# A change to a kernel

A Trainium2 kernel in raw Bass. Each change is traced through the code before it is run; then its result is given, and at the end why.

## The inputs

The reference program's inputs, by name, type and shape:

~~~text
L0_attn_hidden_states: float32 [4, 1024, 128]
L0_attn_w_q: float32 [1024, 128]
L0_attn_w_k: float32 [256, 128]
L0_attn_w_v: float32 [256, 128]
L0_attn_w_o: float32 [128, 1024]
L0_attn_w_kgen: float32 [3, 128]
L0_attn_b_kgen: float32 [3]
L0_attn_w_conv: float32 [128, 1, 3]
L0_attn_b_conv: float32 [128]
L0_ffn_Wr: float32 [128, 8]
L0_ffn_br: float32 [8]
L0_ffn_W1: float32 [8, 128, 512]
L0_ffn_b1: float32 [8, 512]
L0_ffn_W2: float32 [8, 512, 128]
L0_ffn_b2: float32 [8, 128]
L1_attn_Wqkv: float32 [1536, 128]
L1_attn_Wo: float32 [128, 512]
L1_ffn_router_w: float32 [128, 16]
L1_ffn_router_b: float32 [16]
L1_ffn_w1: float32 [16, 128, 256]
L1_ffn_b1: float32 [16, 256]
L1_ffn_w2: float32 [16, 256, 128]
L1_ffn_b2: float32 [16, 128]
~~~

## The kernel

This version passes the check below. Parts that the changes do not touch are left out, as marked.

~~~python
from contextlib import ExitStack
import numpy as np
import concourse.bass as bass
from concourse import mybir
F32, BF16, F16, U32 = (mybir.dt.float32, mybir.dt.bfloat16, mybir.dt.float16, mybir.dt.uint32)
ALU = mybir.AluOpType
ACT = mybir.ActivationFunctionType
AX = mybir.AxisListType.X
P = 128
BANK = 512
START = 1
EPS = 1e-5
def gated_layers(nc, x_in, w_q, w_k, w_v, w_o, w_kgen, b_kgen, w_conv, b_conv,
                 wr0, br0, w1_0, b1_0, w2_0, b2_0, w_qkv, w_o1, wr1, br1, w1_1, b1_1, w2_1, b2_1,
                 pos_t, out):
    B, S, C = x_in.shape
    D = 64
    NH = w_q.shape[0] // D
    NKV = w_k.shape[0] // D
    REP = NH // NKV
    T = S // P
    NT = B * T
    HALF = T // 2
    NCH = S // D
    OC = 2 * (D + 1)
    NS = 18
    E0, F0 = wr0.shape[1], w1_0.shape[2]
    E1, F1 = wr1.shape[1], w1_1.shape[2]
# ... lines 29 to 34 stand in the diff
        col[name] = n
        n += w.shape[0] * w.shape[1] // C
    WCOLS = n
    ctx = ExitStack()
    with ctx:
        def sb(name, shape, dt=F32):
            return ctx.enter_context(nc.sbuf_tensor(name, shape, dt))
        def sem(name):
            return ctx.enter_context(nc.semaphore(name))
        ps = ctx.enter_context(nc.psum_tensor("ps", [P, 8, BANK], F32))
        x_sb = sb("x_sb", [P, NT, C])
        xnt = sb("xnt", [P, B, S + 2])
        big1 = sb("big1", [P, 2, 8, BANK])
        big2 = sb("big2", [P, T, NH * D])
        wt = sb("wt", [P, WCOLS])
# ... lines 50 to 68 stand in the diff
        total = sb("total", [P, NH, T])
        tinv = sb("tinv", [P, NH, T])
# ... lines 71 to 88 left out
        w2e = sb("w2e", [P, F0 // P, C])
        b1e = sb("b1e", [P, F0 // P])
# ... lines 91 to 98 stand in the diff
        zinv1 = sb("zinv1", [P, T])
        wr1_sb = sb("wr1_sb", [P, E1])
# ... lines 101 to 107 left out
        def named(*names):
            return [sem(name) for name in names]
# ... lines 110 to 112 left out
        ident_ready, pool_step, consts_ready, spread_ready, zeros_ready = named(
# ... lines 114 to 121 left out
        wk_ready, k_psum, k_hi, k_ready, v_psum, v_ready, wq_ready, q_psum, q_hi, q_ready = named(
            "wk_ready", "k_psum", "k_hi", "k_ready", "v_psum", "v_ready", "wq_ready", "q_psum", "q_hi",
# ... lines 124 to 131 stand in the diff
        logits_psum, shifted, r_exp, share_ready, st_psum1, e_ready1 = named(
            "logits_psum", "shifted", "r_exp", "share_ready", "st_psum1", "e_ready1")
        ct_psum, ct_ready, b2_psum, b2_ready, experts_loaded = named(
            "ct_psum", "ct_ready", "b2_psum", "b2_ready", "experts_loaded")
        up_psum, up_ready, down_psum, acc_ready, gate1_ready, pos_loaded, ones_ready, masks_ready = named(
            "up_psum", "up_ready", "down_psum", "acc_ready", "gate1_ready", "pos_loaded", "ones_ready",
            "masks_ready")
        h1_ready, v1_psum, v1_ready, w1_ready, qk_psum, qkf_ready, qk_hi, qk_ready = named(
            "h1_ready", "v1_psum", "v1_ready", "w1_ready", "qk_psum", "qkf_ready", "qk_hi", "qk_ready")
        s1_psum, s1_max, mhi1_ready, m1_ready, mt1_psum, mt1_ready, pv1_psum, inv1_ready, att1_ready = named(
# ... lines 142 to 145 left out
        flat1 = big1[:].rearrange("p a b c -> p (a b c)")
# ... lines 147 to 149 left out
        gate1 = flat2[:, 0:NT * C].rearrange("p (t c) -> p t c", c=C)
        att1 = flat2[:, NT * C:NT * C + T * NH1 * D].rearrange("p (t f) -> p t f", t=T)
# ... lines 152 to 157 stand in the diff
        xn = big1[:].rearrange("p a b c -> p (a b c)")[:, 0:NT * C].rearrange("p (t c) -> p t c", c=C)
# ... lines 159 to 165 stand in the diff
        def wide(ap, n):
            shape = list(ap.shape) + [n]
            return ap.unsqueeze(len(ap.shape)).to_broadcast(shape)
        def places(ap):
            return ap.rearrange("p (a b) -> p a b", a=3)
        def chain(signal, ins, eng, tally):
            tally[0] += 1
            ins.then_inc(signal, 1)
            eng.wait_ge(signal, tally[0])
# ... lines 175 to 192 left out
        def _(sp):
# ... lines 194 to 196 left out
            for name, w in names:
                dst = wraw[:, col[name]:col[name] + w.shape[0] * w.shape[1] // C]
# ... lines 199 to 201 left out
                else:
                    sp.dma_start(dst, w).then_inc(weights_loaded, 16)
# ... lines 204 to 210 left out
            sp.dma_start(pos2[0:D, :], pos_t).then_inc(pos_loaded, 16)
            sp.dma_start(pos2[D:P, :], pos_t).then_inc(pos_loaded, 16)
            sp.dma_start(wr1_sb[:], wr1).then_inc(pos_loaded, 16)
            sp.dma_start(br1_sb[:], br1.rearrange("(a e) -> a e", a=1).to_broadcast([P, E1])).then_inc(pos_loaded, 16)
# ... lines 215 to 237 left out
        def _(pool):
            step = [0]
            chain(pool_step, nc.gpsimd.memset(ident[:], 0.0), pool, step)
            nc.gpsimd.affine_select(out=ident[:], in_=ident[:], compare_op=ALU.not_equal, fill=1.0, base=0,
                                    pattern=[[-1, P]], channel_multiplier=1).then_inc(ident_ready, 1)
            nc.gpsimd.memset(xnt[:, :, 0:1], 0.0)
            nc.gpsimd.memset(xnt[:, :, S + 1:S + 2], 0.0)
            nc.gpsimd.memset(third[:], 1.0 / 3.0)
            nc.gpsimd.memset(ones_row[:], 1.0).then_inc(consts_ready, 1)
# ... lines 247 to 254 stand in the diff
                                    pattern=[[-1, P]], channel_multiplier=1)
            nc.gpsimd.affine_select(out=mask_kq[:], in_=mask_kq[:], compare_op=ALU.is_ge, fill=MASKED, base=0,
                                    pattern=[[1, P]], channel_multiplier=-1)
            chain(pool_step, nc.gpsimd.memset(carry[:], 1.0), pool, step)
            nc.gpsimd.memset(carry[:, :, 0:1], 0.0).then_inc(masks_ready, 1)
            pool.nop().then_inc(chunks_summed, 2)
            pool.wait_ge(w_copied, WCOLS // BANK)
            for kv in range(NKV):
# ... lines 263 to 271 left out
            with pool.Fori(0, B) as b:
                pool.wait_ge(q_psum, START + b * NH)
                stage_wq(b * NH, 0, 0, 0)
                stage_wq(b * NH + 1, 0, 1, 1)
                def head(H, g, j, left):
                    if left >= 2:
                        pool.wait_ge(q_psum, START + H + 1)
                        stage_wq(H + 2, g, j + 2, j % 2)
# ... lines 280 to 294 stand in the diff
                    pool.nop(nofuse=True)
                    for i, dst in enumerate((wq_dup[p][:], wk_dup[:, p, :])):
                        src = wt[:, bass.ds(col["qkv"] + h * 3 * D + i * D, D)]
                        nc.gpsimd.tensor_copy(dst[:, 0:D], src)
                        last = nc.gpsimd.tensor_copy(dst[:, D:P], src)
                    last.then_inc(w1_ready, 1)
                pool.wait_ge(qk_psum, START + b * NH1 * 2)
                stage_qk(b * NH1, 0, 0)
# ... lines 303 to 309 left out
        def _(act):
            for started in (g_ready, mt_ready, mt1_ready):
                act.nop().then_inc(started, START)
            def norm_act(L):
# ... lines 314 to 321 left out
                for u in range(B * W1B):
                    act.wait_ge(xt_psum, L * B * W1B + u + 1)
                    nc.scalar.copy(xnt[:, u // W1B, bass.ds(1 + u % W1B * BANK, BANK)], ps[:, u % 2, :]).then_inc(xt_copied, 1)
            norm_act(0)
            for u in range(WCOLS // BANK):
                act.wait_ge(w_psum, u + 1)
                nc.scalar.copy(wt[:, u * BANK:(u + 1) * BANK], ps[:, 2 + u % 2, :]).then_inc(w_copied, 1)
# ... lines 329 to 331 left out
            act.wait_ge(zeros_ready, 1)
# ... lines 333 to 344 stand in the diff
                        u = H * 16 + half * 8 + blk
# ... lines 346 to 353 stand in the diff
                    act.wait_ge(f1_psum, b * 8 + u + 1)
                    nc.scalar.activation(hmid[:, f, half * BANK:(half + 1) * BANK], ps[:, u % 2, :], ACT.Relu,
                                         bias=b1e[:, f:f + 1]).then_inc(f1_ready, 1)
                act.wait_ge(prod_ready, START + b * T)
                for t in range(T):
                    act.wait_ge(f2_psum, b * T + t + 1)
                    nc.scalar.activation(g_cur[:, t, :], ps[:, 2 + t % 2, 0:C], ACT.Silu).then_inc(g_ready, 1)
# ... lines 361 to 367 stand in the diff
                    nc.scalar.copy(vbd[0:D, :, t, 0:D], v_ps[0:D])
# ... lines 369 to 384 stand in the diff
                each_head(act, b, head)
                for t in range(T):
# ... lines 387 to 390 left out
                    nc.scalar.copy(att_t[t % 2][:].rearrange("p a b -> p (a b)"), a_ps).then_inc(at_ready, 1)
            norm_act(1)
            act.wait_ge(shifted, 1)
            nc.scalar.activation(rt[1], rt[0], ACT.Exp).then_inc(r_exp, 1)
            for u in range(NT // 4):
                act.wait_ge(ct_psum, u + 1)
                nc.scalar.copy(att_t[u % 2][0:E1, 0:4, :].rearrange("p a b -> p (a b)"), ps[0:E1, u % 2, :]).then_inc(ct_ready, 1)
                act.wait_ge(b2_psum, u + 1)
                nc.scalar.copy(gate1[:, 4 * u:4 * u + 4, :].rearrange("p a b -> p (a b)"), ps[:, 2 + u % 2, :]).then_inc(b2_ready, 1)
# ... lines 400 to 406 left out
            act.wait_ge(acc_ready, START + NT // 4 * E1 * 4)
            nc.scalar.activation(gate1, gate1, ACT.Silu).then_inc(gate1_ready, 1)
            with act.Fori(0, B) as b:
                for t in range(T):
                    act.wait_ge(v1_psum, b * T + t + 1)
                    nc.scalar.copy(v1[:, :, t, 0:D], ps[:, 4 + t % 2, :].rearrange("p (h d) -> p h d", d=D)).then_inc(v1_ready, 1)
# ... lines 413 to 424 stand in the diff
                        u = H * NU + unit_index(half, blk)
                        act.wait_ge(st_psum1, u + 1)
# ... lines 427 to 446 stand in the diff
                each_head1(act, b, head1)
                for t in range(T):
# ... lines 449 to 451 left out
                    nc.scalar.copy(att_t[t % 2][:, 0:4, :].rearrange("p a b -> p (a b)"), ps[:, t % 2, :]).then_inc(at1_ready, 1)
# ... lines 453 to 467 stand in the diff
                bs = lambda b: slice(b * T, (b + 1) * T)
                for b in range(B):
                    if L == 0:
                        dve.wait_ge(x_loaded[b], 16)
                    do(nc.vector.tensor_reduce(stat[:, 0, bs(b)], x_sb[:, bs(b), :], AX, ALU.add))
                    do(nc.vector.tensor_scalar(stat[:, 1, bs(b)], stat[:, 0, bs(b)], 1.0 / C, None, ALU.mult))
                    nc.vector.tensor_tensor(xn[:, bs(b), :], x_sb[:, bs(b), :], wide(stat[:, 1, bs(b)], C),
                                            ALU.subtract).then_inc(centered, 1)
                for b in range(B):
                    dve.wait_ge(squared, L * B + b + 1)
                    do(nc.vector.tensor_reduce(stat[:, 0, bs(b)], sq[:, bs(b), :], AX, ALU.add))
                    nc.vector.tensor_scalar(stat[:, 2, bs(b)], stat[:, 0, bs(b)], 1.0 / C, EPS, ALU.mult,
                                            ALU.add).then_inc(var_ready, 1)
                for b in range(B):
# ... lines 482 to 484 left out
                    nc.vector.tensor_tensor(xn[:, bs(b), :], xn[:, bs(b), :], wide(stat[:, 0, bs(b)], C),
                                            ALU.mult).then_inc(normed, 1)
# ... lines 487 to 490 left out
            nc.vector.tensor_scalar(ctx_mean[:], stat[:, 1, 0:B], 1.0 / S, None, ALU.mult).then_inc(ctx_ready, 1)
# ... lines 492 to 504 left out
            with dve.Fori(0, B) as b:
                wg = lambda k: conv_wg[:, b, k:k + 1]
                nc.vector.tensor_scalar(hcur[:], xnt[:, b, 1:S + 1], wg(1), wg(3), ALU.mult, ALU.add).then_inc(conv_step, 1)
                dve.wait_ge(conv_step, b * 2 + 1)
                nc.vector.scalar_tensor_tensor(out=hcur[:], in0=xnt[:, b, 0:S], scalar=wg(0), in1=hcur[:],
                                               op0=ALU.mult, op1=ALU.add).then_inc(conv_step, 1)
                dve.wait_ge(conv_step, b * 2 + 2)
                nc.vector.scalar_tensor_tensor(out=hcur[:], in0=xnt[:, b, 2:S + 2], scalar=wg(2), in1=hcur[:],
                                               op0=ALU.mult, op1=ALU.add).then_inc(conv_ready, 1)
                for kv in range(NKV):
                    dve.wait_ge(k_hi, b * NKV + kv + 1)
                    k_ps = ps[:, 2 * (kv % 2):2 * (kv % 2) + 2, :].rearrange("p a b -> p (a b)")
# ... lines 517 to 523 stand in the diff
                        dve.wait_ge(m_ready, START + H * 2 + t // HALF)
                    nc.vector.tensor_reduce(negm[:, t % HALF, :], s_ps.rearrange("p (c k) -> p c k", k=D), AX,
                                            ALU.max, negate=True).then_inc(s_max, 1)
                    if t % HALF == HALF - 1:
# ... lines 528 to 534 stand in the diff
                q_rest(b * NH + 1, 1)
                for t in range(T):
                    maxima(b * NH, t)
                def head(H, g, j, left):
                    for t in range(T):
                        n = H * T + t
                        w, sw = weighted_sb[t % 2], sumw[j % 2]
                        z = o_ps[:, :, :, D]
                        dve.wait_ge(pv_psum, START + n + 1)
                        nc.vector.reciprocal(places(zinv[:]), z).then_inc(inv_ready, 1)
                        dve.wait_ge(inv_ready, n + 1)
                        nc.vector.tensor_tensor(places(sw[:, t, :]), z, places(zinv[:]), ALU.mult).then_inc(sumw_ready, 1)
                        dve.wait_ge(sumw_ready, n + 1)
# ... lines 548 to 559 stand in the diff
                                            sw[:, :, 0:NCH], AX, ALU.add).then_inc(total_ready, 1)
                each_head(dve, b, head)
                dve.wait_ge(total_ready, (b + 1) * NH)
                nc.vector.tensor_scalar(tinv[:], total[:], 1e-9, None, ALU.add).then_inc(tinv_ready, 1)
# ... lines 564 to 566 left out
                dve.wait_ge(chunks_summed, (b + 1) * NH * T + 2)
                for t in range(T):
                    heads = big2[:, t, :].rearrange("p (h d) -> p h d", d=D)
                    nc.vector.tensor_tensor(heads, heads, wide(tinv[:, :, t], D), ALU.mult).then_inc(att_normed, 1)
                dve.wait_ge(g_ready, START + ((b + 1) * T))
                for t in range(T):
                    dve.wait_ge(y_psum, b * T + t + 1)
                    nc.vector.tensor_tensor(prod[t % 2][:], ps[:, 4 + t % 2, 0:C], g_cur[:, t, :], ALU.mult).then_inc(prod_ready, 1)
                    dve.wait_ge(prod_ready, START + b * T + t + 1)
                    xt = x_sb[:, bass.ds(b * T + t, 1), :].rearrange("p a c -> p (a c)")
                    nc.vector.tensor_tensor(xt, xt, prod[t % 2][:], ALU.add).then_inc(x_ready, 1)
# ... lines 578 to 584 stand in the diff
            rb = br1_sb[:].unsqueeze(1).to_broadcast([P, NT, E1])
            row = stat[:, 0, :]
            do(nc.vector.tensor_tensor(rt[0], logits, rb, ALU.add))
            do(nc.vector.tensor_reduce(row, rt[0], AX, ALU.max))
            nc.vector.tensor_tensor(rt[0], rt[0], wide(row, E1), ALU.subtract).then_inc(shifted, 1)
            dve.wait_ge(r_exp, 1)
            do(nc.vector.tensor_reduce(stat[:, 1, :], rt[1], AX, ALU.add))
# ... lines 592 to 610 left out
            nc.vector.tensor_tensor(share[:], rt[2], wide(stat[:, 2, :], E1), ALU.mult).then_inc(share_ready, 1)
            dve.wait_ge(share_ready, 1)
            dve.wait_ge(b2_ready, NT // 4)
            with dve.Fori(0, NT // 4) as k:
                for e in range(E1):
                    dve.wait_ge(down_psum, k * E1 + e + 1)
                    for t in range(4):
# ... lines 618 to 620 left out
                        dst = whole if e == E1 - 1 else acc[:, t, :]
                        if e > 0:
                            dve.wait_ge(acc_ready, START + n - 3)
                        nc.vector.scalar_tensor_tensor(
                            out=dst, in0=ps[:, 4 + e % 2, t * C:(t + 1) * C],
                            scalar=share[:, bass.ds(k * 4 + t, 1), e:e + 1].rearrange("p a c -> p (a c)"), in1=src,
                            op0=ALU.mult, op1=ALU.add).then_inc(acc_ready, 1)
            with dve.Fori(0, B) as b:
                nc.vector.tensor_copy(hcur[:], xnt[:, b, 1:S + 1]).then_inc(h1_ready, 1)
                def finish_qk(H, p):
                    for i in range(2):
# ... lines 632 to 641 stand in the diff
                def maxima1(H, t):
                    dve.wait_ge(s1_psum, H * T + t + 1)
                    if t % HALF == 0:
                        dve.wait_ge(m1_ready, START + H * 2 + t // HALF)
                    nc.vector.tensor_reduce(negm1[:, t % HALF, :], s_ps[:, 0:(t + 1) * P], AX, ALU.max,
                                            negate=True).then_inc(s1_max, 1)
                    if t % HALF == HALF - 1:
# ... lines 649 to 655 stand in the diff
                finish_qk(b * NH1, 0)
                finish_qk(b * NH1 + 1, 1)
                for t in range(T):
                    maxima1(b * NH1, t)
                def head1(H, h, p, left):
                    for t in range(T):
# ... lines 662 to 667 left out
                        nc.vector.tensor_scalar(att1[:, t, bass.ds(h * D, D)], ps[:, 4 + t % 2, 0:D], zinv1[:, t:t + 1],
                                                None, ALU.mult).then_inc(att1_ready, 1)
# ... lines 670 to 673 left out
                for t in range(T):
                    dve.wait_ge(y1_psum, b * T + t + 1)
                    gt = gate1[:, bass.ds(b * T + t, 1), :].rearrange("p a c -> p (a c)")
                    nc.vector.tensor_tensor(prod[t % 2][:], ps[:, 4 + t % 2, 0:C], gt, ALU.mult).then_inc(prod1_ready, 1)
                    dve.wait_ge(prod1_ready, b * T + t + 1)
                    xt = x_sb[:, bass.ds(b * T + t, 1), :].rearrange("p a c -> p (a c)")
                    nc.vector.tensor_tensor(xt, xt, prod[t % 2][:], ALU.add).then_inc(x1_ready, 1)
        @block.tensor
        def _(pe):
# ... lines 683 to 713 left out
            pe.wait_ge(spread_ready, 1)
            pe.wait_ge(xt_copied, B * W1B)
            pe.wait_ge(w_copied, WCOLS // BANK)
            pe.wait_ge(conv_ready, 1)
            pe.wait_ge(zeros_ready, 1)
            with pe.Fori(0, B) as b:
                pe.wait_ge(expert_loaded, b * 64 + 64)
                for u in range(F0 // P * W1B):
# ... lines 722 to 724 left out
                    nc.tensor.matmul(ps[:, u % 2, :], w1e[:, f * P:(f + 1) * P],
                                     xnt[:, b, bass.ds(1 + half * BANK, BANK)], start=True, stop=True).then_inc(f1_psum, 1)
# ... lines 727 to 737 left out
                for kv in range(NKV):
                    if kv == 1:
                        pe.wait_ge(g_ready, START + ((b + 1) * T))
                    if kv >= 2:
                        pe.wait_ge(k_ready, b * NKV + kv - 1)
# ... lines 743 to 746 left out
                for t in range(T):
                    if t >= 2:
                        pe.wait_ge(v_ready, b * T + t - 1)
                    nc.tensor.matmul(ps[:, 4 + t % 2, 0:NKV * D], hcur[:, t * P:(t + 1) * P],
                                     wt[:, col["v"]:col["v"] + NKV * D], start=True, stop=True).then_inc(v_psum, 1)
# ... lines 752 to 757 left out
                def scores(H, g, p, t, wait):
                    if wait:
                        pe.wait_ge(s_max, H * T + t)
                    for i in range(W1B):
                        last = nc.tensor.matmul(ps[:, i, :], qhi[p][:, t * P:(t + 1) * P],
                                                kst[:, g, i * BANK:(i + 1) * BANK], start=True, stop=True)
                    last.then_inc(s_psum, 1)
# ... lines 765 to 771 stand in the diff
                        if blk == units[0]:
                            pe.wait_ge(mt_ready, START + H * 2 + half + 1)
                        if not (first and blk < 2):
                            pe.wait_ge(e_ready, u - 1)
# ... lines 776 to 783 stand in the diff
                queries(b * NH, 0)
                pe.wait_ge(q_ready, b * NH + 1)
                queries(b * NH + 1, 1)
                pe.wait_ge(q_ready, b * NH + 2)
                for t in range(T):
                    scores(b * NH, 0, 0, t, t > 0)
                    if t == HALF - 1:
                        turn_maxima(b * NH, 0)
                turned_scores(b * NH, 0, 0, 0, range(8), first=True)
                def head(H, g, j, left):
                    p = j % 2
# ... lines 795 to 802 stand in the diff
                                                    big1[:, t // HALF, blk, bass.ds(t % HALF * P, P)],
                                                    vbd[:, g, blk, :], start=True, stop=True)
                        last.then_inc(pv_psum, 1)
# ... lines 806 to 809 left out
                        if left >= 1:
                            if t == HALF + 1 and left >= 2:
                                pe.wait_ge(q_ready, H + 3)
# ... lines 813 to 816 left out
                            turned_scores(H + 1, g_next, p_next, 0, (2 * t - 8, 2 * t - 7))
# ... lines 818 to 824 stand in the diff
                        pe.wait_ge(at_ready, b * T + t - 1)
                    for f in range(8):
                        last = nc.tensor.transpose(ps[:, 2 * (t % 2) + f // 4, bass.ds(f % 4 * P, P)],
                                                   big2[:, t, f * P:(f + 1) * P], ident[:])
                    last.then_inc(at_psum, 1)
                    if t >= 2:
                        pe.wait_ge(prod_ready, START + b * T + t - 1)
# ... lines 832 to 860 left out
            with pe.Fori(0, B) as b, pe.Fori(0, W1B) as half:
# ... lines 862 to 870 left out
                def down(e):
                    n = k * E1 + e
                    pe.wait_ge(up_ready, n * 2 + 2)
                    if e >= 2:
                        pe.wait_ge(acc_ready, START + n * 4 - 4)
# ... lines 876 to 881 left out
                pe.wait_ge(acc_ready, START + k * E1 * 4)
# ... lines 883 to 888 left out
            pe.wait_ge(acc_ready, START + NT // 4 * E1 * 4)
            with pe.Fori(0, B) as b:
# ... lines 891 to 904 left out
                def scores1(H, p, t, wait):
# ... lines 906 to 908 left out
                    for c in range(last_bank + 1):
                        n = min(BANK, (t + 1) * P - c * BANK)
                        last = nc.tensor.matmul(ps[:, c, 0:n], qhi[p][:, t * P:(t + 1) * P],
                                                kst[:, p, c * BANK:c * BANK + n], start=True, stop=(c < last_bank))
                    d = t * P % BANK
                    nc.tensor.matmul(ps[:, last_bank, d:d + P], ident_h[:], mask_qk[:], start=False,
                                     stop=True).then_inc(s1_psum, 1)
# ... lines 916 to 922 stand in the diff
                        c0 = unit_cols(half, blk)
                        if blk == 0 or (half, blk) == units[0]:
                            pe.wait_ge(mt1_ready, START + H * 2 + half + 1)
                        if not (first and blk < 2):
                            pe.wait_ge(e_ready1, u - 1)
                        dst = ps[:, 2 + blk % 2, c0:BANK]
# ... lines 929 to 936 stand in the diff
                                                    start=False, stop=True)
                        last.then_inc(st_psum1, 1)
                pe.wait_ge(v1_ready, (b + 1) * T)
                project(b * NH1, 0, 0)
                pe.wait_ge(qkf_ready, b * NH1 * 2 + 1)
                project(b * NH1, 0, 1)
                pe.wait_ge(qkf_ready, b * NH1 * 2 + 2)
                project(b * NH1 + 1, 1, 0)
                pe.wait_ge(qkf_ready, b * NH1 * 2 + 3)
                project(b * NH1 + 1, 1, 1)
                pe.wait_ge(qk_ready, START + b * NH1 * 2 + 4)
# ... lines 948 to 952 left out
                def head1(H, h, p, left):
                    for t in range(T):
                        n = H * T + t
                        half = t // HALF
                        pe.wait_ge(att1_ready, START + (n - 1 if t > 0 else n))
                        for blk in range(t + 1):
                            if t % HALF == 0:
                                pe.wait_ge(e_ready1, H * NU + unit_index(half, blk) + 1)
                            if t % HALF != 0 and blk == t:
                                pe.wait_ge(e_ready1, H * NU + unit_index(half, blk) + 1)
# ... lines 963 to 977 left out
                    if left >= 2:
                        pe.wait_ge(s1_max, (H + 2) * T)
                        project(H + 2, p, 0)
                        pe.wait_ge(qkf_ready, (H + 2) * 2 + 1)
                        project(H + 2, p, 1)
                        pe.wait_ge(qk_ready, START + ((H + 2) * 2 + 2))
                each_head1(pe, b, head1)
                for t in range(T):
                    if t == 0:
                        pe.wait_ge(att1_ready, START + ((b + 1) * NH1 * T))
# ... lines 988 to 1023 left out
~~~

## The check

Each version is built for the chip and then run in the instruction-level simulator with its race detector on. The run must end, and the outputs must be finite and agree with the reference within bounds. A version can fail by a data race, a semaphore race, a deadlock, NaN or inf, wrong values, a read of memory that it has not written, or a refusal by the build. The simulator fills memory that was never written with NaN and refuses most reads of bytes that still belong to an earlier tile.

## Change 1, to the kernel above

~~~diff
--- before.py
+++ after.py
@@ -29,6 +29,7 @@
     NH1 = w_o1.shape[1] // D
     SCALE = float(D) ** -0.5
     MASKED = -1e30
+    F16_MAX = 65504.0
     names = [("q", w_q), ("k", w_k), ("v", w_v), ("o", w_o), ("qkv", w_qkv), ("o1", w_o1)]
     col, n = {}, 0
     for name, w in names:
@@ -50,19 +51,19 @@
         hcur = sb("hcur", [P, S])
         g_cur = sb("g_cur", [P, T, C])
         kst = sb("kst", [P, NKV, S], F16)
+        kst2 = sb("kst2", [P, NKV, S], F16)
         vbd = sb("vbd", [P, NKV, T, OC])
         qhi = [sb(f"qhi{i}", [P, S], F16) for i in range(2)]
-        qlo = [sb(f"qlo{i}", [P, S], F16) for i in range(2)]
+        q2 = [sb(f"q2{i}", [P, S], F16) for i in range(2)]
         wq_dup = [sb(f"wq_dup{i}", [P, P]) for i in range(2)]
         wk_dup = sb("wk_dup", [P, NKV, P])
-        weighted_sb = [sb(f"weighted{i}", [P, NS, D]) for i in range(2)]
+        weighted_sb = [sb(f"weighted{i}", [P, NCH, D]) for i in range(2)]
         ident = sb("ident", [P, P])
         ident_h = sb("ident_h", [P, P], BF16)
         row_chunk = sb("row_chunk", [P, 16])
-        spread = sb("spread", [P, T, P], BF16)
+        ident_f16 = sb("ident_f16", [P, P], F16)
         negm = sb("negm", [P, HALF, 16])
-        mhl = sb("mhl", [P, HALF, 32], BF16)
-        mt = [sb(f"mt{i}", [P, HALF, P], BF16) for i in range(2)]
+        mhl = sb("mhl", [P, HALF, 32], F16)
         zinv = sb("zinv", [P, NS])
         coef = sb("coef", [P, NS])
         sumw = [sb(f"sumw{i}", [P, T, NS]) for i in range(2)]
@@ -91,8 +92,6 @@
         b2e = sb("b2e", [1, C])
         ones_row = sb("ones_row", [1, P])
         pos2 = sb("pos2", [P, S])
-        qkf = sb("qkf", [P, S])
-        spread1 = sb("spread1", [P, P], BF16)
         mask_qk = sb("mask_qk", [P, P], BF16)
         mask_kq = sb("mask_kq", [P, P], BF16)
         negm1 = sb("negm1", [P, HALF, 1])
@@ -124,8 +123,9 @@
             "q_ready")
         s_psum, s_max, mhi_ready, m_ready, mt_psum, mt_ready = named(
             "s_psum", "s_max", "mhi_ready", "m_ready", "mt_psum", "mt_ready")
-        st_psum, e_ready, pv_psum, inv_ready, sumw_ready, coef_ready, weighted, halved = named(
-            "st_psum", "e_ready", "pv_psum", "inv_ready", "sumw_ready", "coef_ready", "weighted", "halved")
+        st_psum, e_ready, pv_psum, inv_ready, sumw_ready, coef_ready, weighted_a, weighted = named(
+            "st_psum", "e_ready", "pv_psum", "inv_ready", "sumw_ready", "coef_ready", "weighted_a",
+            "weighted")
         tree_step, chunks_summed, total_ready = named("tree_step", "chunks_summed", "total_ready")
         tinv_ready, att_normed, at_psum, at_ready, y_psum, prod_ready, x_ready = named(
             "tinv_ready", "att_normed", "at_psum", "at_ready", "y_psum", "prod_ready", "x_ready")
@@ -152,6 +152,7 @@
         mid1 = flat2[:, NT * C:NT * C + 4 * 2 * BANK].rearrange("p (a f t) -> p a f t", a=4, f=F1 // P)
         rt = [flat2[:, NT * C + i * BANK:NT * C + (i + 1) * BANK].rearrange("p (t e) -> p t e", e=E1)
               for i in range(7)]
+        qkf = weighted_sb[0][:].rearrange("p a b -> p (a b)")
         v1 = vbd[:].rearrange("p k t c -> p (k t c)").rearrange("p (h t c) -> p h t c", h=NH1, t=T)
         NU = HALF + T
         UNITS = [[(0, blk) for blk in range(HALF)], [(1, blk) for blk in range(T)]]
@@ -159,7 +160,8 @@
         sq = big1[:].rearrange("p a b c -> p (a b c)")[:, NT * C:2 * NT * C].rearrange("p (t c) -> p t c", c=C)
         wraw = big2[:].rearrange("p a b -> p (a b)")[:, 0:WCOLS]
         hmid = big2[:].rearrange("p a b -> p (a b)")[:, 0:F0 // P * S].rearrange("p (f t) -> p f t", f=F0 // P)
-        mt_ps = ps[:, 7, :].bitcast(BF16)[:, 0:P]
+        MROWS = slice(D, D + 32)
+        mt_ps = ps[:, 7, :].bitcast(F16)[:, 0:P]
         o_ps = ps[:, 4:7, 0:3 * OC].rearrange("p a (b c) -> p a b c", c=D + 1)
         s_ps = ps[:, 0:2, :].rearrange("p a b -> p (a b)")
         W1B = S // BANK
@@ -247,8 +249,9 @@
             chain(pool_step, nc.gpsimd.memset(vbd[:], 0.0), pool, step)
             nc.gpsimd.memset(vbd[0:D, :, :, D:D + 1], 1.0)
             chain(pool_step, nc.gpsimd.memset(vbd[D:P, :, :, OC - 1:OC], 1.0), pool, step)
-            nc.gpsimd.memset(mt[0][:], 0.0)
-            nc.gpsimd.memset(mt[1][:], 0.0).then_inc(zeros_ready, 1)
+            nc.gpsimd.memset(kst2[:], 0.0)
+            nc.gpsimd.memset(q2[0][:], 0.0)
+            nc.gpsimd.memset(q2[1][:], 0.0).then_inc(zeros_ready, 1)
             chain(pool_step, nc.gpsimd.memset(mask_qk[:], 0.0), pool, step)
             chain(pool_step, nc.gpsimd.memset(mask_kq[:], 0.0), pool, step)
             nc.gpsimd.affine_select(out=mask_qk[:], in_=mask_qk[:], compare_op=ALU.is_ge, fill=MASKED, base=0,
@@ -280,15 +283,18 @@
                     for t in range(T):
                         n = H * T + t
                         w = weighted_sb[t % 2]
-                        pool.wait_ge(halved, n + 1)
+                        pool.wait_ge(weighted, START + n + 1)
+                        nc.gpsimd.tensor_tensor(w[:, 0:8, :], w[:, 0:8, :], w[:, 8:16, :], ALU.add).then_inc(tree_step, 1)
+                        pool.wait_ge(tree_step, n * 3 + 1)
                         nc.gpsimd.tensor_tensor(w[:, 0:4, :], w[:, 0:4, :], w[:, 4:8, :], ALU.add).then_inc(tree_step, 1)
-                        pool.wait_ge(tree_step, n * 2 + 1)
+                        pool.wait_ge(tree_step, n * 3 + 2)
                         nc.gpsimd.tensor_tensor(w[:, 0:2, :], w[:, 0:2, :], w[:, 2:4, :], ALU.add).then_inc(tree_step, 1)
-                        pool.wait_ge(tree_step, n * 2 + 2)
+                        pool.wait_ge(tree_step, n * 3 + 3)
                         nc.gpsimd.tensor_tensor(big2[:, t, bass.ds(g * REP * D + j * D, D)], w[:, 0, :], w[:, 1, :],
                                                 ALU.add).then_inc(chunks_summed, 1)
                 each_head(pool, b, head)
             pool.wait_ge(x_ready, B * T)
+            chain(pool_step, nc.gpsimd.memset(kst2[MROWS, 0:2, :], 1.0), pool, step)
             nc.gpsimd.memset(v1[:, :, :, D:D + 1], 1.0).then_inc(ones_ready, 1)
             with pool.Fori(0, B) as b:
                 def stage_qk(H, h, p):
@@ -333,12 +339,12 @@
             with act.Fori(0, B) as b:
                 def q_leading(H, p):
                     act.wait_ge(q_psum, START + H + 1)
-                    nc.scalar.copy(qhi[p][:], s_ps).then_inc(q_hi, 1)
-                def max_rows(H, half):
+                    nc.scalar.mul(qhi[p][:], s_ps, SCALE).then_inc(q_hi, 1)
+                def max_rows(H, p, half):
                     act.wait_ge(mt_psum, START + H * 2 + half + 1)
                     for t in range(HALF):
-                        rows = slice(32 * t, 32 * t + 32)
-                        last = nc.scalar.copy(mt[half][rows, t, :], mt_ps[rows, :])
+                        c0 = half * BANK + t * P
+                        last = nc.scalar.copy(q2[p][MROWS, c0:c0 + P], mt_ps[32 * t:32 * t + 32, :])
                     last.then_inc(mt_ready, 1)
                 def exps(H, half, units, tiles_done=None):
                     for blk in units:
@@ -346,8 +352,8 @@
                         act.wait_ge(st_psum, u + 1)
                         if tiles_done is not None:
                             act.wait_ge(pv_psum, START + tiles_done)
-                        nc.scalar.activation(big1[:, half, blk, :], ps[:, 2 + blk % 2, :], ACT.Exp,
-                                             scale=SCALE).then_inc(e_ready, 1)
+                        nc.scalar.activation(big1[:, half, blk, :], ps[:, 2 + blk % 2, :],
+                                             ACT.Exp).then_inc(e_ready, 1)
                 act.wait_ge(expert_loaded, b * 64 + 64)
                 for u in range(F0 // P * W1B):
                     f, half = u // W1B, u % W1B
@@ -361,7 +367,8 @@
                 for kv in range(NKV):
                     act.wait_ge(k_psum, b * NKV + kv + 1)
                     k_ps = ps[:, 2 * (kv % 2):2 * (kv % 2) + 2, :].rearrange("p a b -> p (a b)")
-                    nc.scalar.copy(kst[:, kv, :], k_ps).then_inc(k_hi, 1)
+                    nc.scalar.copy(kst[:, kv, :], k_ps)
+                    nc.scalar.copy(kst2[0:D, kv, :], k_ps[0:D]).then_inc(k_hi, 1)
                 for t in range(T):
                     act.wait_ge(v_psum, b * T + t + 1)
                     v_ps = ps[:, 4 + t % 2, 0:NKV * D].rearrange("p (k d) -> p k d", d=D)
@@ -369,16 +376,17 @@
                     nc.scalar.copy(vbd[D:P, :, t, D + 1:OC - 1], v_ps[D:P]).then_inc(v_ready, 1)
                 q_leading(b * NH, 0)
                 q_leading(b * NH + 1, 1)
-                max_rows(b * NH, 0)
+                max_rows(b * NH, 0, 0)
                 exps(b * NH, 0, range(8))
                 def head(H, g, j, left):
-                    max_rows(H, 1)
+                    p = j % 2
+                    max_rows(H, p, 1)
                     for t in range(T):
                         if t < HALF:
                             exps(H, 1, (2 * t, 2 * t + 1), H * T)
                         elif left >= 1:
                             if t == HALF:
-                                max_rows(H + 1, 0)
+                                max_rows(H + 1, 1 - p, 0)
                             exps(H + 1, 0, (2 * t - 8, 2 * t - 7), H * T + HALF)
                         if t == HALF and left >= 2:
                             q_leading(H + 2, j % 2)
@@ -413,12 +421,16 @@
                 def leading(H, p):
                     for i in range(2):
                         act.wait_ge(qkf_ready, H * 2 + i + 1)
-                        nc.scalar.copy(qhi[p][:] if i == 0 else kst[:, p, :], qkf[:]).then_inc(qk_hi, 1)
-                def max_rows1(H, half):
+                        if i == 0:
+                            nc.scalar.mul(qhi[p][:], qkf, SCALE).then_inc(qk_hi, 1)
+                        else:
+                            nc.scalar.copy(kst[:, p, :], qkf)
+                            nc.scalar.copy(kst2[0:D, p, :], qkf[0:D]).then_inc(qk_hi, 1)
+                def max_rows1(H, p, half):
                     act.wait_ge(mt1_psum, START + H * 2 + half + 1)
                     for t in range(HALF):
-                        rows = slice(32 * t, 32 * t + 32)
-                        last = nc.scalar.copy(mt[half][rows, t, :], mt_ps[rows, :])
+                        c0 = half * BANK + t * P
+                        last = nc.scalar.copy(q2[p][MROWS, c0:c0 + P], mt_ps[32 * t:32 * t + 32, :])
                     last.then_inc(mt1_ready, 1)
                 def exps1(H, units, tiles_done=None):
                     for half, blk in units:
@@ -427,20 +439,20 @@
                         if tiles_done is not None:
                             act.wait_ge(pv1_psum, START + tiles_done)
                         c0 = unit_cols(half, blk)
-                        nc.scalar.activation(big1[:, half, blk, c0:BANK], ps[:, 2 + blk % 2, c0:BANK], ACT.Exp,
-                                             scale=SCALE).then_inc(e_ready1, 1)
+                        nc.scalar.activation(big1[:, half, blk, c0:BANK], ps[:, 2 + blk % 2, c0:BANK],
+                                             ACT.Exp).then_inc(e_ready1, 1)
                 leading(b * NH1, 0)
                 leading(b * NH1 + 1, 1)
-                max_rows1(b * NH1, 0)
+                max_rows1(b * NH1, 0, 0)
                 exps1(b * NH1, UNITS[0])
                 def head1(H, h, p, left):
-                    max_rows1(H, 1)
+                    max_rows1(H, p, 1)
                     for t in range(T):
                         if t < HALF:
                             exps1(H, UNITS[1][2 * t:2 * t + 2], H * T)
                         elif left >= 1:
                             if t == HALF:
-                                max_rows1(H + 1, 0)
+                                max_rows1(H + 1, 1 - p, 0)
                             exps1(H + 1, UNITS[0][t - HALF:t - HALF + 1], H * T + HALF)
                         if t == T - 1 and left >= 2:
                             leading(H + 2, p)
@@ -453,15 +465,19 @@
         @block.vector
         def _(dve):
             step = [0]
-            for started in (prod_ready, m_ready, weighted, acc_ready, qk_ready, m1_ready, att1_ready):
+            for started in (prod_ready, m_ready, weighted, weighted_a, acc_ready, qk_ready, m1_ready, att1_ready):
                 dve.nop().then_inc(started, START)
             def do(ins):
                 chain(dve_step, ins, dve, step)
             dve.wait_ge(ident_ready, 1)
             do(nc.vector.tensor_copy(ident_h[:], ident[:]))
             do(nc.vector.tensor_reduce(row_chunk[:], ident[:].rearrange("p (s c) -> p c s", c=16), AX, ALU.add))
-            nc.vector.tensor_copy(spread[:].rearrange("p t (h k) -> p (t h) k", k=D),
-                                  wide(row_chunk[:], D)).then_inc(spread_ready, 1)
+            nc.vector.tensor_copy(ident_f16[:], ident[:])
+            dve.wait_ge(zeros_ready, 1)
+            for kv in range(NKV):
+                last = nc.vector.tensor_copy(kst2[MROWS, kv, :].rearrange("p (c k) -> p c k", k=D),
+                                             wide(row_chunk[MROWS, :], D))
+            last.then_inc(spread_ready, 1)
             do(nc.vector.memset(ps[:, 6, 2 * OC:3 * OC], 0.0))
             do(nc.vector.memset(o_ps[:, 2, 4:6, D:D + 1], 1.0))
             def norm_dve(L):
@@ -517,7 +533,8 @@
                     nc.vector.tensor_tensor(kst[D:P, kv, :], k_ps[D:P], kst[D:P, kv, :], ALU.subtract).then_inc(k_ready, 1)
                 def q_rest(H, p):
                     dve.wait_ge(q_hi, H + 1)
-                    nc.vector.tensor_tensor(qlo[p][:], s_ps, qhi[p][:], ALU.subtract).then_inc(q_ready, 1)
+                    nc.vector.scalar_tensor_tensor(out=q2[p][0:D, :], in0=s_ps[0:D], scalar=SCALE, in1=qhi[p][0:D, :],
+                                                   op0=ALU.mult, op1=ALU.subtract).then_inc(q_ready, 1)
                 def maxima(H, t):
                     dve.wait_ge(s_psum, H * T + t + 1)
                     if t % HALF == 0:
@@ -528,7 +545,8 @@
                         n = H * 2 + t // HALF
                         dve.wait_ge(s_max, H * T + t + 1)
                         dve.wait_ge(mt_psum, START + n)
-                        nc.vector.tensor_copy(mhl[:, :, 0:16], negm[:]).then_inc(mhi_ready, 1)
+                        nc.vector.tensor_scalar(mhl[:, :, 0:16], negm[:], F16_MAX, -F16_MAX, ALU.min,
+                                                ALU.max).then_inc(mhi_ready, 1)
                         dve.wait_ge(mhi_ready, n + 1)
                         nc.vector.tensor_tensor(mhl[:, :, 16:32], negm[:], mhl[:, :, 0:16], ALU.subtract).then_inc(m_ready, 1)
                 q_rest(b * NH, 0)
@@ -548,12 +566,13 @@
                         nc.vector.tensor_tensor(coef[:], sw[:, t, :], zinv[:], ALU.mult).then_inc(coef_ready, 1)
                         dve.wait_ge(coef_ready, n + 1)
                         dve.wait_ge(chunks_summed, n + 1)
-                        nc.vector.tensor_tensor(w[:].rearrange("p (a b) d -> p a b d", a=3), o_ps[:, :, :, 0:D],
-                                                wide(places(coef[:]), D), ALU.mult).then_inc(weighted, 1)
+                        nc.vector.tensor_tensor(w[:, 0:12, :].rearrange("p (a b) d -> p a b d", a=2),
+                                                o_ps[:, 0:2, :, 0:D], wide(places(coef[:])[:, 0:2, :], D),
+                                                ALU.mult).then_inc(weighted_a, 1)
+                        nc.vector.tensor_tensor(w[:, 12:16, :], o_ps[:, 2, 0:4, 0:D], wide(coef[:, 12:16], D),
+                                                ALU.mult).then_inc(weighted, 1)
                         if left >= 1:
                             maxima(H + 1, t)
-                        dve.wait_ge(weighted, START + n + 1)
-                        nc.vector.tensor_tensor(w[:, 0:8, :], w[:, 0:8, :], w[:, 8:16, :], ALU.add).then_inc(halved, 1)
                         if t == HALF and left >= 2:
                             q_rest(H + 2, j % 2)
                     nc.vector.tensor_reduce(total[:, bass.ds(g * REP + j, 1), :].rearrange("p a t -> p (a t)"),
@@ -578,7 +597,6 @@
             dve.wait_ge(x_ready, B * T)
             norm_dve(1)
             do(nc.vector.memset(mhl[:], 0.0))
-            nc.vector.tensor_copy(spread1[:], row_chunk[:, 0:1].to_broadcast([P, P]))
             dve.wait_ge(logits_psum, 1)
             dve.wait_ge(pos_loaded, 16 * 7)
             logits = ps[:, 6, :].rearrange("p (t e) -> p t e", e=E1)
@@ -632,10 +650,12 @@
                         n = H * 2 + i
                         dve.wait_ge(qk_psum, START + n + 1)
                         dve.wait_ge(qk_ready, START + n)
-                        nc.vector.tensor_tensor(qkf[:], s_ps, pos2[:], ALU.add).then_inc(qkf_ready, 1)
+                        nc.vector.tensor_tensor(qkf, s_ps, pos2[:], ALU.add).then_inc(qkf_ready, 1)
                         dve.wait_ge(qk_hi, n + 1)
                         if i == 0:
-                            nc.vector.tensor_tensor(qlo[p][:], qkf[:], qhi[p][:], ALU.subtract).then_inc(qk_ready, 1)
+                            nc.vector.scalar_tensor_tensor(out=q2[p][0:D, :], in0=qkf[0:D], scalar=SCALE,
+                                                           in1=qhi[p][0:D, :], op0=ALU.mult,
+                                                           op1=ALU.subtract).then_inc(qk_ready, 1)
                         else:
                             nc.vector.tensor_tensor(kst[D:P, p, :], qkf[D:P], kst[D:P, p, :],
                                                     ALU.subtract).then_inc(qk_ready, 1)
@@ -649,7 +669,8 @@
                         n = H * 2 + t // HALF
                         dve.wait_ge(s1_max, H * T + t + 1)
                         dve.wait_ge(mt1_psum, START + n)
-                        nc.vector.tensor_copy(mhl[:, :, 0:1], negm1[:]).then_inc(mhi1_ready, 1)
+                        nc.vector.tensor_scalar(mhl[:, :, 0:1], negm1[:], F16_MAX, -F16_MAX, ALU.min,
+                                                ALU.max).then_inc(mhi1_ready, 1)
                         dve.wait_ge(mhi1_ready, n + 1)
                         nc.vector.tensor_tensor(mhl[:, :, 16:17], negm1[:], mhl[:, :, 0:1],
                                                 ALU.subtract).then_inc(m1_ready, 1)
@@ -765,7 +786,7 @@
                 def turn_maxima(H, half):
                     pe.wait_ge(m_ready, START + H * 2 + half + 1)
                     pe.wait_ge(mt_ready, START + H * 2 + half)
-                    nc.tensor.transpose(mt_ps, mhl[:].rearrange("p a b -> p (a b)"), ident_h[:]).then_inc(mt_psum, 1)
+                    nc.tensor.transpose(mt_ps, mhl[:].rearrange("p a b -> p (a b)"), ident_f16[:]).then_inc(mt_psum, 1)
                 def turned_scores(H, g, p, half, units, first=False):
                     for blk in units:
                         u = H * 16 + half * 8 + blk
@@ -776,8 +797,7 @@
                         dst = ps[:, 2 + blk % 2, :]
                         kb = kst[:, g, blk * P:(blk + 1) * P]
                         nc.tensor.matmul(dst, kb, qhi[p][:, half * BANK:(half + 1) * BANK], start=True, stop=False)
-                        nc.tensor.matmul(dst, kb, qlo[p][:, half * BANK:(half + 1) * BANK], start=False, stop=False)
-                        nc.tensor.matmul(dst, spread[:, blk, :], mt[half][:].rearrange("p a b -> p (a b)"),
+                        nc.tensor.matmul(dst, kst2[:, g, blk * P:(blk + 1) * P], q2[p][:, half * BANK:(half + 1) * BANK],
                                          start=False, stop=True).then_inc(st_psum, 1)
                 pe.wait_ge(k_ready, (b + 1) * NKV)
                 pe.wait_ge(v_ready, (b + 1) * T)
@@ -795,8 +815,11 @@
                     g_next, p_next = (g, 1 - p) if j < REP - 1 else (g + 1, 1 - p)
                     for t in range(T):
                         n = H * T + t
-                        pe.wait_ge(weighted, START + n)
                         for blk in range(T):
+                            if blk == 0:
+                                pe.wait_ge(weighted_a, START + n)
+                            if blk == 6:
+                                pe.wait_ge(weighted, START + n)
                             if t % HALF == 0:
                                 pe.wait_ge(e_ready, H * 16 + t // HALF * 8 + blk + 1)
                             last = nc.tensor.matmul(ps[:, 4 + blk // 3, bass.ds(blk % 3 * OC, OC)],
@@ -818,7 +841,9 @@
                         if t == HALF and left >= 2:
                             pe.wait_ge(s_max, (H + 1) * T + t + 1)
                             queries(H + 2, p)
+                nc.disable_value_cache = True
                 each_head(pe, b, head)
+                nc.disable_value_cache = False
                 for t in range(T):
                     pe.wait_ge(att_normed, b * T + t + 1)
                     if t >= 2:
@@ -916,7 +941,7 @@
                 def turn_maxima1(H, half):
                     pe.wait_ge(m1_ready, START + H * 2 + half + 1)
                     pe.wait_ge(mt1_ready, START + H * 2 + half)
-                    nc.tensor.transpose(mt_ps, mhl[:].rearrange("p a b -> p (a b)"), ident_h[:]).then_inc(mt1_psum, 1)
+                    nc.tensor.transpose(mt_ps, mhl[:].rearrange("p a b -> p (a b)"), ident_f16[:]).then_inc(mt1_psum, 1)
                 def turned_scores1(H, p, units, first=False):
                     for half, blk in units:
                         u = H * NU + unit_index(half, blk)
@@ -929,8 +954,7 @@
                         kb = kst[:, p, blk * P:(blk + 1) * P]
                         q0 = half * BANK + c0
                         nc.tensor.matmul(dst, kb, qhi[p][:, q0:(half + 1) * BANK], start=True, stop=False)
-                        nc.tensor.matmul(dst, kb, qlo[p][:, q0:(half + 1) * BANK], start=False, stop=False)
-                        last = nc.tensor.matmul(dst, spread1[:], mt[half][:].rearrange("p a b -> p (a b)")[:, c0:BANK],
+                        last = nc.tensor.matmul(dst, kst2[:, p, blk * P:(blk + 1) * P], q2[p][:, q0:(half + 1) * BANK],
                                                 start=False, stop=(blk < half * HALF))
                         if blk >= half * HALF:
                             last = nc.tensor.matmul(ps[:, 2 + blk % 2, c0:c0 + P], ident_h[:], mask_kq[:],
~~~

### Trace

1. Hunks in diff order.
- Constant `F16_MAX`.
- Buffers: `kst2` [P,NKV,S] F16 and `ident_f16` are added. `qlo` becomes `q2`, `weighted_sb` shrinks from NS to NCH rows, and `mhl` becomes F16. `spread`, `mt`, `qkf` and `spread1` go.
- Semaphores: `halved` goes, `weighted_a` comes.
- Views: `qkf` aliases `weighted_sb[0]`; `MROWS` = 64:96; `mt_ps` (bank 7) is now F16.
- Pool: memsets of `kst2` and `q2`; the tree takes three counted steps; a memset of `kst2[MROWS, 0:2, :]` precedes layer 1.
- ACT: scaled `qhi`; `max_rows` writes `q2[p][MROWS]`; the exps lose `scale`; `kst2[0:D]` is copied.
- DVE: chunk pattern into `kst2`; scaled low parts; clamped maxima; weighted product split over banks 4-5 and 6.
- PE: two score matmuls instead of three; F16 transposes; split waits; value cache off around `each_head`.

2. Sizes. The eight transposes of 128 columns make NH*D = 1024, so NH = 16. `ps[:, 4 + t % 2, :]` split as (h d) gives NH1 = 8, and the `v1` view of `vbd` with 65-wide rows gives NKV = 4. S = 1024, T = 8, HALF = 4, NCH = 16. Per partition: `kst2` +8192 and `ident_f16` +256; `weighted` -1024, `spread` -2048, `mt` -2048, `qkf` -4096, `spread1` -256. The net is -1024 bytes, so space closes.

3. Is the new contraction the same sum? The first matmul is `kst` (k_hi in 0:64, k_lo in 64:128) times `qhi`, duplicated on both halves. The second is `kst2` times `q2`: rows 0:64 give k_hi·q_lo, rows 64:96 give pattern times maxima, rows 96:128 are zero times zero from the Pool memsets. Only k_lo·q_lo is lost, which is second order in F16 rounding. No row is left unwritten.

4. Is the pattern right? `row_chunk` sums `ident` as "(s c) -> c s" with c=16, so `row_chunk[p, c]` is 1 when p % 16 = c. Partition 64+r therefore marks chunk r % 16. `mhl` columns 0:16 hold the high part and 16:32 the low part; after transpose, row 32t+r holds column r of tile t. `mt_ps[32*t:32*t+32, :]` goes to `q2[p][MROWS, half*BANK + t*P ...]`; t=3, half=1 lands at 896:1024. Row 64+5 (high) and row 64+21 (low) both mark chunk 5. The mapping closes.

5. Does SCALE get applied exactly once? `qhi` is `mul(..., SCALE)`, and `q2` low is s_ps*SCALE minus `qhi`. The maxima come from scores on scaled `qhi`, and `ACT.Exp` has no scale. Layer 1 does the same with `qkf`, including the position added beforehand. The mask -1e30 stays unscaled and still drives exp to zero. High plus low F16 retains about 22 bits of the maximum, and the clamp keeps the high part finite.

6. Operand legality. The transpose has F16 input, F16 identity and F16 output; the Trainium skill says transposes write the input dtype uncast, and warns that 2-byte outputs go in aligned pairs. 128 contiguous columns from the bank's start meet that condition. ACT reads PSUM partitions 32t and writes SBUF partitions 64:96, each one whole quadrant. ACT may read any dtype from PSUM. `scalar_tensor_tensor` takes one PSUM input and one SBUF input from partition 0, so neither the one-PSUM-input limit nor the two-SBUF-quadrant hazard arises. For i = 0 of `finish_qk`, `qkf[0:D]` and `qhi[p][0:D]` both start in quadrant 0.

7. First writes. Pool zeros `kst2`, `q2[0]`, `q2[1]`, with `zeros_ready` on the last. DVE waits `zeros_ready` before the pattern copies; ACT has `act.wait_ge(zeros_ready, 1)` before its loop. Could DVE's early wait cycle with Pool? The Pool lines printed before `zeros_ready` wait only on `pool_step`. PE waits `spread_ready`, attached to the last of four copies and after `ident_f16`; the DVE queue is FIFO. This closes.

8. Reuse of `q2[p]`. Head H+2 overwrites it. `max_rows(H+2, p, 0)` waits `mt_psum`, raised by a PE transpose issued after head H's score matmuls; the skill says MATMULs complete in program order. `q_rest(H+2)` waits `q_hi`, which follows `q_psum` from `queries(H + 2, p)`, issued at t = HALF, after head H's second-half scores, whose exps ACT runs at t = 0 to 3. For H+1, half 1 is written in columns 512:1024, apart from the 0:512 that PE reads for half 0. No overlap remains.

9. `kst2[0:D]`: two ACT copies, then `k_hi` on the second. DVE's subtract touches only `kst[D:P]`, after `k_hi`. PE waits `k_ready` for all kv. In layer 1, `qk_hi` is on the second copy, and the next `qkf` write waits `qk_ready`, which follows that `qk_hi`. Closed.

10. Split product. Blocks 0-5 occupy banks 4-5 and blocks 6-7 columns 0:260 of bank 6. `w[:, 0:12, :]` is [P,2,6,64] from `o_ps[:, 0:2, :, 0:D]`; `w[:, 12:16, :]` is [P,4,64] from bank 6. For n=0 PE waits `weighted_a` and `weighted` at 1, the START nops. For n=9 it waits 10, meaning tiles 0..8 are done. PE may write bank 4 while DVE reads bank 6: different banks. Both denominator reads precede `weighted_a` through `inv_ready`, `sumw_ready` and `coef_ready`. No collision.

11. Tree. Pool waits `weighted` START+n+1; the earlier product finishes first on the FIFO DVE queue. `tree_step` targets are 3n+1, 3n+2, 3n+3; the last tile of a head leaves the next n*3 exact. DVE's `chunks_summed` n+1 (with 2 preloaded) covers tile n-2, which used the same slot. The removed `halved` wait took only the DVE half-add with it. The final add takes two disjoint rows. No cycle appears: Pool tile n needs only DVE tile n.

12. Layer 1. `qkf` is 16*64 = 1024 wide, matching S. Pool's last reads of `weighted_sb[0]` precede `chunks_summed`, which DVE awaits. The `kst2[MROWS, 0:2, :]` memset follows `x_ready` B*T, hence all layer 0 score reads. Layer 1 uses p = 0, 1 only. All 32 rows become 1, and `mhl` is zero except columns 0 and 16, so the sum is high plus low. The memset is chained before the one carrying `ones_ready`. The PE wait on `ones_ready` is among left-out lines; `v1`'s ones column already needs it, but its exact place is not printed.

13. `nc.disable_value_cache` brackets only the PE `each_head`. It changes how register expressions are produced, not their values.

14. Forecast. No printed line gives a fault. The riskiest new access is PE's layer 1 read of `kst2[MROWS]` against the Pool memset, ordered by `ones_ready` if PE waits for it before the scores. For the split bank reuse, `pe.wait_ge(weighted, START + n)` at blk 6 closes the matter. A pass is expected, with the unseen wait and the builder switch as the remaining risk.

Verdict before the run: it passes the check (chance of passing: 82 in 100).

### Result

The version passed the check.

## Why change 1 passed

A near version failed with a data race:

~~~text
RaceCondition: Serialization hazard (Pool instruction with Q7 core 0 writing SBUF partitions 64-79 then Pool instruction with Q7 core 4 writing SBUF partitions 64-79): the earlier instruction is Pool instruction #2220 and engine Pool is only synchronized with Pool instructions through #2219 when the current instruction issues; two Q7 cores both reading, or both writing, the same 16 SBUF partitions at the same time can corrupt data and hang the Pool engine (seen on trn2 hardware). Make the Pool engine wait for the earlier instruction's completion before it issues the current one.
Earlier instruction:
[cut]
~~~

From that version to this one:

~~~diff
--- before.py
+++ after.py
@@ -295,5 +295,5 @@
                 each_head(pool, b, head)
             pool.wait_ge(x_ready, B * T)
-            nc.gpsimd.memset(kst2[MROWS, 0:2, :], 1.0)
+            chain(pool_step, nc.gpsimd.memset(kst2[MROWS, 0:2, :], 1.0), pool, step)
             nc.gpsimd.memset(v1[:, :, :, D:D + 1], 1.0).then_inc(ones_ready, 1)
             with pool.Fori(0, B) as b:
~~~

The easiest place to break is the pair of Pool memsets before layer 1. `kst2[MROWS, 0:2, :]` starts at partition 64, because `MROWS = slice(D, D + 32)` with D = 64. A Pool compute instruction counts its Q7 cores from the operand's start partition, so core 0 writes partitions 64-79. The next memset, `v1[:, :, :, D:D + 1]`, starts at partition 0, so its core 4 writes the same 64-79. The buffers differ, but the 16 partitions are shared.

The Trainium skill's GPSIMD page says consecutive Pool instructions are no barrier between cores: each core starts the next instruction as soon as its own share is done. The deciding rule, that two cores must not both write the same 16 partitions at once, comes from the message.

The near version issued the first memset bare and was refused for core 0 followed by core 4 on partitions 64-79. The text of both instructions is cut from the message, but the cores and partitions fit this pair, and the only differing line is the first memset. Here `chain(pool_step, ..., pool, step)` increments `pool_step` on completion, and `eng.wait_ge(signal, tally[0])` holds Pool until then, so the second memset cannot overlap it. The simulator pass proves nothing more about the chip.

The trace in hindsight. The forecast was right, but the reasons missed the main risk. Step 12 noted "The memset is chained before the one carrying `ones_ready`" without saying why a chain is needed between writes to different buffers. Step 14 then ranked PE's read of `kst2[MROWS]` as riskiest; the near version's failure was between Pool cores.

Step 11 is false in "The removed `halved` wait took only the DVE half-add with it": `dve.wait_ge(weighted, START + n + 1)` was removed too, harmlessly, since Pool now waits on that count before its own half-add.

Steps 12 and 14 rested on a left-out PE wait for `ones_ready`; the pass settles that doubt, and the one about the value cache switch, for this simulator run.

To carry over. When a change adds a Pool instruction whose operand starts at a partition other than 0, map each core's 16 partitions from that start and, for a neighbour before or after it in which a different core also reads, or also writes, the same partitions, check that Pool waits for the earlier one's completion before the later one, even in another buffer.
